# A change to a kernel

A Trainium2 kernel in raw Bass. Each change is traced through the code before it is run; then its result is given, and at the end why.

## The reference

~~~python
import numpy as np
import jax
import jax.numpy as jnp
def _softmax(x, axis=-1):
    return jax.nn.softmax(x, axis=axis)
def _gelu(x):
    return jax.nn.gelu(x, approximate=True)
def _silu(x):
    return jax.nn.silu(x)
def _sigmoid(x):
    return jax.nn.sigmoid(x)
def _layernorm(x, axis=-1, eps=1e-05):
    m = jnp.mean(x, axis=axis, keepdims=True)
    v = jnp.var(x, axis=axis, keepdims=True)
    return (x - m) / jnp.sqrt(v + eps)
def _scatter_add(tgt, idx, src, axis=0):
    return tgt.at[idx].add(src)
def _segment_sum(src, seg, n):
    return jax.ops.segment_sum(src, seg, n)
kernel_name = 'mk_rec_standalone_d1_rec_r8_17ae1a'
def setup_inputs(seed: int=0):
    np.random.seed(seed)
    _w = jnp.asarray
    def _rec_inputs():
        import jax
        import jax.numpy as jnp
        _rk = jax.random.key(seed)
        r_x = -0.000104943 + 0.999951 * jax.random.normal(jax.random.fold_in(_rk, 1), (1024, 24, 1024), jnp.float32)
        return r_x
    r_x = _rec_inputs()
    def _L0_rec_setup():
        import jax, jax.numpy as jnp
        import numpy as np
        B = 1024
        T = 24
        S = 1024
        key = jax.random.key(seed)
        k1, k2, k3, k4, k5 = jax.random.split(key, 5)
        x = jax.random.normal(k1, (B, T, S), dtype=jnp.float32)
        W1 = jax.random.normal(k2, (S, T), dtype=jnp.float32) * (1.0 / np.sqrt(T))
        b1 = jax.random.normal(k3, (S,), dtype=jnp.float32) * 0.01
        W2 = jax.random.normal(k4, (S, S), dtype=jnp.float32) * (1.0 / np.sqrt(S))
        b2 = jax.random.normal(k5, (S,), dtype=jnp.float32) * 0.01
        return {'x': x, 'W1': W1, 'b1': b1, 'W2': W2, 'b2': b2}
    _L0_rec_all = _L0_rec_setup()
    _L0_rec_in = {k: v for k, v in _L0_rec_all.items() if k in ('W1', 'b1', 'W2', 'b2')}
    del _L0_rec_all
    return {'r_x': r_x, 'L0_rec_W1': _L0_rec_in['W1'], 'L0_rec_b1': _L0_rec_in['b1'], 'L0_rec_W2': _L0_rec_in['W2'], 'L0_rec_b2': _L0_rec_in['b2']}
def reference(r_x, L0_rec_W1, L0_rec_b1, L0_rec_W2, L0_rec_b2):
    import jax
    import jax.numpy as jnp
    def _L0_rec_ref(x, W1, b1, W2, b2):
        import jax, jax.numpy as jnp
        import numpy as np
        B = 1024
        T = 24
        S = 1024
        h = jax.nn.sigmoid(jnp.einsum('bts,st->bs', x, W1) + b1)
        return h @ W2.T + b2
    y = _L0_rec_ref(r_x, L0_rec_W1, L0_rec_b1, L0_rec_W2, L0_rec_b2)
    return y
_drawn_inputs = setup_inputs
def setup_inputs(seed=0):
    import zlib
    import numpy as np
    out = dict(_drawn_inputs(seed))
    spreads = {}
    factors = {'L0_rec_b1': 8.0, 'L0_rec_b2': 3.149}
    for name, (base, spread) in spreads.items():
        noise = np.random.default_rng([zlib.crc32(name.encode()), seed]).standard_normal(out[name].shape)
        drawn = base * np.exp(spread * noise) if base else spread * noise
        out[name] = jnp.asarray(drawn.astype(out[name].dtype))
    for name, factor in factors.items():
        out[name] = (out[name] * factor).astype(out[name].dtype)
    return out
~~~

## The kernel

This version passes the check below. Lines that stand in the diff are not repeated here, as marked.

~~~python
from contextlib import ExitStack
import concourse.bass as bass
from concourse import mybir
F32 = mybir.dt.float32
F32R = mybir.dt.float32r
ALU = mybir.AluOpType
ACT = mybir.ActivationFunctionType
# ... lines 8 to 19 stand in the diff
    JT = BANK // P
    SC = S // P
# ... lines 22 to 62 stand in the diff
    with ExitStack() as ctx:
        def sb(name, shape, dt=F32):
            return ctx.enter_context(nc.sbuf_tensor(name, shape, dt))
        def sem(name):
            return ctx.enter_context(nc.semaphore(name))
        ring = sb("ring", [P, RING, JT, BANK])
        nat = sb("nat", [P, NATS, HALF, BANK])
# ... lines 70 to 79 stand in the diff
        w1 = sb("w1", [P, SC * T])
        b1row = sb("b1row", [SC, P])
        b1col = sb("b1col", [P, SC])
# ... lines 83 to 89 stand in the diff
        b1_loaded = sem("b1_loaded")
        b2_loaded = sem("b2_loaded")
        b2_zeroed = sem("b2_zeroed")
        b2_rounded = sem("b2_rounded")
        b2_ready = sem("b2_ready")
        ones_ready = sem("ones_ready")
        ident_zeroed = sem("ident_zeroed")
        ident_ready = sem("ident_ready")
        set_turned = sem("set_turned")
        set_kept = sem("set_kept")
        w2_turned = sem("w2_turned")
        w_hi_ready = sem("w_hi_ready")
        w_lo_ready = sem("w_lo_ready")
        unit_turned = sem("unit_turned")
        unit_added = sem("unit_added")
        nat_weighed = sem("nat_weighed")
        nat_added = sem("nat_added")
        h_ready = sem("h_ready")
        h_hi_ready = sem("h_hi_ready")
        h_lo_ready = sem("h_lo_ready")
        tail_hi = sem("tail_hi")
        tail_lo = sem("tail_lo")
# ... lines 112 to 132 stand in the diff
        ROWS = [(0, k) for k in range(NK0)] + [(1, k) for k in range(NK)] + [(0, k) for k in range(NK0, NK)]
        W2S = {14 + 3 * m if m < SC else 58 + 3 * (m - SC): m for m in range(OH * SC)}
        @block.sync
        def _(sp):
# ... lines 137 to 159 stand in the diff
                        sp.wait_ge(w2_turned, SC)
                        sp.dma_start(y[:, :, :], w2_v[1]).then_inc(w2_loaded[1], 16)
            for n in range(OUTS):
                j, cols = out_half(n)
# ... lines 164 to 188 stand in the diff
                    pe.wait_ge(w_lo_ready, SC)
                elif q >= 2:
                    pe.wait_ge(set_kept, q - 1)
                if q == 0:
                    pe.wait_ge(b1_loaded, 16)
                    pe.transpose(pbank[0][:, 0:SC], b1row[:, :], ident[0:SC, 0:SC]).then_inc(set_turned, 1)
                    return
                if q == 1:
                    pe.wait_ge(w1_loaded, 16)
                half, k = ROWS[q - 1]
                for a in range(4):
                    row = w1[:, bass.ds((half * 4 + a) * T + k, 1)].to_broadcast([P, P])
                    mm = pe.transpose(pbank[q % 2][:, a * P:(a + 1) * P], row, ident[:, :])
                mm.then_inc(set_turned, 1)
            def turn_w2(m):
                n, c = divmod(m, SC)
                if c == 0:
                    pe.wait_ge(w2_loaded[n], 16)
                    pe.wait_ge(set_kept, (EARLY, SETN)[n])
                if m >= 2:
                    pe.wait_ge(w_lo_ready, m - 1)
# ... lines 210 to 249 stand in the diff
                    mm.then_inc(out_summed, 1)
            pe.wait_ge(ident_ready, 1)
            for i in range(NS):
                for v in range(len(units[i])):
                    turn_unit(i, v)
                    if i == 0 and v in SETS:
# ... lines 256 to 293 stand in the diff
                    nc.vector.scalar_tensor_tensor(out=total, in0=bank, scalar=weight, in1=total,
                                                   op0=ALU.mult, op1=ALU.add).then_inc(unit_added, 1)
            def split_w2(m):
                n, c = divmod(m, SC)
                cols = slice(n * BANK, (n + 1) * BANK)
# ... lines 299 to 330 stand in the diff
            for p in (0, 32):
                act.dma_start(h[p:p + 1, 0:OH, :], b2.rearrange("(a h n) -> a h n", a=1, n=BANK)).then_inc(b2_loaded, 16)
            def keep_set(q):
                act.wait_ge(set_turned, q + 1)
                if q == 0:
                    nc.scalar.copy(b1col[:, :], pbank[0][:, 0:SC]).then_inc(set_kept, 1)
                    return
                half, k = ROWS[q - 1]
                nc.scalar.copy(w1all[:, k, half * BANK:(half + 1) * BANK], pbank[q % 2][:, :]).then_inc(set_kept, 1)
            def high_w2(m):
                n, c = divmod(m, SC)
                act.wait_ge(w2_turned, m + 1)
                nc.scalar.copy(w_hi[:, c, n * BANK:(n + 1) * BANK], pbank[m % 2][:, :]).then_inc(w_hi_ready, 1)
            act.wait_ge(b2_loaded, 32)
            act.wait_ge(b2_zeroed, 1)
            for p in (0, 32):
                nc.scalar.copy(b2x[p:p + 1, :].rearrange("a (h n) -> a h n", n=BANK),
                               h[p:p + 1, 0:OH, :]).then_inc(b2_rounded, 1)
            for q in range(EARLY):
                keep_set(q)
            for m in range(SC):
                high_w2(m)
            for q in range(EARLY, SETN):
# ... lines 354 to 388 stand in the diff
            pool.wait_ge(ident_zeroed, 1)
            nc.gpsimd.affine_select(out=ident[:, :], in_=ident[:, :], compare_op=ALU.not_equal, fill=1.0, base=0,
                                    pattern=[[-1, P]], channel_multiplier=1).then_inc(ident_ready, 1)
            nc.gpsimd.memset(b2x[:, :].bitcast(F32), 0.0).then_inc(b2_zeroed, 1)
            nc.gpsimd.memset(ones[:, :].bitcast(F32), 1.0).then_inc(ones_ready, 1)
            pool.wait_ge(ones_ready, 1)
            pool.wait_ge(b2_zeroed, 1)
            pool.wait_ge(b2_rounded, 2)
            low = b2x[32:33, :].rearrange("a (h n) -> a h n", n=BANK)
            nc.gpsimd.tensor_tensor(low, h[32:33, 0:OH, :], low.bitcast(F32), ALU.subtract).then_inc(b2_ready, 1)
# ... lines 399 to 430 stand in the diff
    import concourse.bacc as bacc
    from concourse.bass_utils import run_bass_kernel_spmd as run
    nc = bacc.Bacc("TRN2", target_bir_lowering=False, num_devices=1)
    arrays, args = {}, []
    for name in _INS:
        a = np.ascontiguousarray(inputs[name])
        arrays[f"in_{name}"] = a
        args.append(nc.dram_tensor(f"in_{name}", a.shape, mybir.dt.from_np(a.dtype), kind="ExternalInput").ap())
    rows, cols = inputs["r_x"].shape[0], inputs["L0_rec_W2"].shape[0]
    args.append(nc.dram_tensor("out_y", (rows, cols), F32, kind="ExternalOutput").ap())
    rec_kernel(nc, *args)
    r = run(nc, [arrays], core_ids=[0])
    return r.results[0]["out_y"]
~~~

## The check

Each version is built for the chip and then run in the instruction-level simulator with its race detector on. The run must end, and the outputs must be finite and agree with the reference within bounds. A version can fail by a data race, a semaphore race, a deadlock, NaN or inf, wrong values, a read of memory that it has not written, or a refusal by the build. The simulator fills memory that was never written with NaN and refuses most reads of bytes that still belong to an earlier tile. The race detector takes semaphore waits and drains, with what follows from them, as order. Queue order serves between TensorE's matmuls and transposes, except in the row-tile case below; on another engine it does not order a compute instruction's write after an earlier compute instruction's read, whatever the distance. It also counts as data races, when nothing orders them, two engines on one PSUM bank and 32-partition quadrant, reads included; two matmuls from different row tiles of one tiling mode into one bank and quadrant; and two Pool instructions in which different Q7 cores both read or both write the same 16 partitions, the cores being counted from each operand's start partition. A wait on an engine's compute instruction covers its earlier compute instructions. Most reads of SBUF or PSUM bytes last written under another tensor's name are refused, padding included.

## Change 1, to the kernel above

~~~diff
--- before.py
+++ after.py
@@ -8,12 +8,13 @@
 P = 128
 BANK = 512
 STAGES = (
-    (0, 0, 4, 4, (2, 3, 5, 7, 9, 11, 13, 15, 17, 18), "keep"),
-    (0, 4, 4, 6, (0, 2, 3, 5, 6, 8, 9, 11, 12, 14, 15, 17), "last"),
-    (4, 0, 3, 6, (0, 2, 3, 5, 6, 8, 9, 11, 12, 14, 15, 17), "keep"),
-    (4, 3, 3, 6, (0, 2, 3, 5, 6, 8, 9, 11, 12, 14, 15, 17), "add"),
-    (4, 6, 2, 6, (0, 2, 3, 5, 6, 8, 9, 11, 12, 13), "last"),
+    (0, 0, 4, 0, (2, 3, 5, 7, 9, 11, 13, 15, 17, 18), "keep"),
+    (0, 4, 6, 0, (0, 2, 3, 5, 6, 8, 9, 11, 12, 14, 15, 17), "last"),
+    (4, 0, 6, 6, (0, 2, 3, 5, 6, 8, 9, 11, 12, 14, 18, 20, 21, 23), "keep"),
+    (4, 4, 6, 10, (1, 3, 4, 6, 7, 9, 11, 13), "last"),
 )
+CUT = 2
+NC = 4
 def rec_kernel(nc, x, W1, b1, W2, b2, out):
     B, T, S = x.shape
     O = W2.shape[0]
@@ -22,41 +23,66 @@
     OH = O // BANK
     NS = len(STAGES)
     LAST = NS - 1
-    CMAX = 4
     RING = 5
     NATS = 6
     XBANKS = 6
+    REST = 12
     assert (B, T, S, O) == (2 * BANK, 24, 1024, 1024)
-    chunks = [s[2] for s in STAGES]
-    pools = [s[3] for s in STAGES]
+    pools = [s[2] for s in STAGES]
+    splits = [s[3] for s in STAGES]
     fate = [s[5] for s in STAGES]
     NK0, NK = pools[0], max(pools)
     HALF = JT // 2
+    halves = [[(0, CUT), (CUT, JT - CUT)] if r else [(0, JT)] for r in splits]
+    loads = [[(t, 0, JT) for t in range(pools[i], T - splits[i])] for i in range(NS)]
+    for i in range(NS):
+        loads[i] += [(t, *half) for half in halves[i] for t in range(T - splits[i], T) if splits[i]]
     units = []
     for i in range(NS):
-        order = [("x", t, c) for t in range(pools[i], T - 2) for c in range(chunks[i])]
-        order += [("n", 0, c) for c in range(chunks[i])]
-        order += [("x", t, c) for t in range(T - 2, T) for c in range(chunks[i])]
+        order = []
+        for t, row, n in loads[i]:
+            if t == T - 2:
+                order += [("n", 0, c, row, n) for c in range(NC)]
+            order += [("x", t, c, row, n) for c in range(NC)]
         units.append(order)
     first_unit = [sum(len(o) for o in units[:i]) for i in range(NS)]
     UNITS = sum(len(o) for o in units)
-    first_h = [sum(chunks[:i]) for i in range(NS)]
+    sums = [[(c, *half) for half in halves[i] for c in range(NC)] for i in range(NS)]
+    sums[LAST] = [(c, 0, CUT) for c in range(NC)] + [(c, j, 1) for j in range(CUT, JT) for c in range(NC)]
+    first_sum = [sum(len(o) for o in sums[:i]) for i in range(NS)]
+    TAIL = NC
     OUTS = OH * JT
     kept_at = [OUTS * sum(f == "keep" for f in fate[:i]) for i in range(NS)]
     added_at = [OUTS * sum(f != "keep" for f in fate[:i]) for i in range(NS)]
-    item_of, item_end = {}, []
+    SUBS = JT // min(CUT, JT - CUT)
+    held, use_end, signals = {}, [], {}
     for i in range(NS):
-        for t in range(pools[i], T):
-            item_of[i, t] = len(item_end)
-            item_end.append(first_unit[i] + units[i].index(("x", t, chunks[i] - 1)))
+        for v, (t, row, n) in enumerate(loads[i]):
+            if v and n < JT and loads[i][v - 1][2] == n and held[i, loads[i][v - 1][0], loads[i][v - 1][1]][1] + 2 <= JT // n:
+                sub = held[i, loads[i][v - 1][0], loads[i][v - 1][1]][1] + 1
+            else:
+                use_end.append(0)
+                sub = 0
+            use = len(use_end) - 1
+            signals[use % RING, sub] = signals.get((use % RING, sub), 0) + 16
+            held[i, t, row] = (use, sub, signals[use % RING, sub])
+            use_end[use] = first_unit[i] + units[i].index(("x", t, NC - 1, row, n))
     parts = [(i, k, f) for i in range(NS) for k in range(pools[i]) for f in range(2)]
     first_part = [2 * sum(pools[:i]) for i in range(NS)]
-    def sum_turned(i):
-        return first_unit[i] + units[i].index(("n", 0, chunks[i] - 1)) + 1
+    def sum_turned(i, f):
+        return first_unit[i] + max(v for v, u in enumerate(units[i])
+                                   if u[0] == "n" and u[3] < (f + 1) * HALF and u[3] + u[4] > f * HALF) + 1
     def sums_made(m):
         return m + 1 - 2 * (parts[m][0] + 1)
-    def chunk_end(i, c):
-        return first_unit[i] + max(v for v, u in enumerate(units[i]) if u[2] == c) + 1
+    def sum_end(i, p):
+        c, row, n = sums[i][p]
+        return first_unit[i] + max(v for v, u in enumerate(units[i]) if u[2] == c and u[3] <= row < u[3] + u[4]) + 1
+    def sum_of(i, c, j):
+        return max(p for p, (sc, row, n) in enumerate(sums[i]) if sc == c and row <= j < row + n)
+    def unit_before(i, v):
+        c, row, n = units[i][v][2:]
+        same = [w for w in range(v) if units[i][w][2] == c and units[i][w][3] < row + n and units[i][w][3] + units[i][w][4] > row]
+        return same[-1] if same else None
     x_v = x.rearrange("(j p) t s -> p j t s", p=P)
     out_v = out.rearrange("(j p) o -> p j o", p=P)
     w2_v = W2.rearrange("(h j p) s -> h p j s", p=P, j=JT)
@@ -70,10 +96,10 @@
         w_hi = sb("w_hi", [P, SC, O], F32R)
         w_lo = sb("w_lo", [P, SC, O], F32R)
         y = sb("y", [P, JT, O])
-        acc = sb("acc", [P, CMAX, BANK])
-        h = sb("h", [P, CMAX, BANK])
-        h_hi = sb("h_hi", [P, CMAX, BANK], F32R)
-        h_lo = sb("h_lo", [P, CMAX, BANK], F32R)
+        acc = sb("acc", [P, NC, BANK])
+        h = sb("h", [P, NC, BANK])
+        h_hi = sb("h_hi", [P, NC, BANK], F32R)
+        h_lo = sb("h_lo", [P, NC, BANK], F32R)
         w1all = sb("w1all", [P, NK, S])
         b2x = sb("b2x", [P, O], F32R)
         ones = sb("ones", [P, P], F32R)
@@ -83,7 +109,7 @@
         ident = sb("ident", [P, P])
         xbank = [ctx.enter_context(nc.psum_tensor(f"xbank{n}", [P, BANK], F32)) for n in range(XBANKS)]
         pbank = [ctx.enter_context(nc.psum_tensor(f"pbank{n}", [P, BANK], F32)) for n in range(2)]
-        x_loaded = [sem(f"x_loaded{n}") for n in range(RING)]
+        x_loaded = [[sem(f"x_loaded{n}_{k}") for k in range(SUBS)] for n in range(RING)]
         nat_loaded = [sem(f"nat_loaded{n}") for n in range(NATS)]
         w2_loaded = [sem(f"w2_loaded{n}") for n in range(OH)]
         w1_loaded = sem("w1_loaded")
@@ -112,21 +138,45 @@
         out_summed = sem("out_summed")
         part_kept = sem("part_kept")
         y_added = sem("y_added")
-        group_stored = sem("group_stored")
+        group_stored = [sem(f"group_stored{n}") for n in range(2)]
         stored = sem("stored")
         block = ctx.enter_context(nc.Block())
         def out_half(n):
             j, oh = divmod(n, OH)
             return j, slice(oh * BANK, (oh + 1) * BANK)
         def steps_of(i):
-            return 3 * chunks[i] + (fate[i] == "keep")
-        def steps_due(i, v):
-            steps = OUTS * steps_of(i - 1)
-            lead = 2 * chunks[i]
-            span = len(units[i]) * (4 if i < LAST else 3) // 5 - lead
-            return max(0, min(steps, -(-(v - lead + 1) * steps // span)))
-        def outs_due(i, v):
-            return steps_due(i, v) // steps_of(i - 1)
+            return 3 * NC + (fate[i] == "keep")
+        def part_end(i):
+            return first_unit[i] + max(v for v, u in enumerate(units[i]) if u[3] == 0) + 1
+        FIRST = OUTS * steps_of(0) + OUTS * steps_of(1)
+        AHEAD = 16
+        LATE = 8
+        HEAD = OH * CUT * steps_of(LAST)
+        STRETCHES = (
+            (OUTS * steps_of(0), first_unit[1] + 2 * NC, first_unit[1] + len(units[1]) * 4 // 5),
+            (OUTS * steps_of(1), first_unit[2] + 2 * NC, part_end(2) + NC),
+            (AHEAD, part_end(2) + 2 * NC, first_unit[3]),
+            (OUTS * steps_of(2) - AHEAD - LATE, first_unit[3], part_end(3)),
+            (LATE, part_end(3), part_end(3) + 2 * NC),
+            (HEAD - REST, part_end(3) + 2 * NC, UNITS),
+        )
+        tiles_to = [0]
+        for order in units:
+            for unit in order:
+                tiles_to.append(tiles_to[-1] + unit[4])
+        def steps_due(u):
+            due = 0
+            for steps, a, b in STRETCHES:
+                if u >= a:
+                    due += -(-steps * (tiles_to[min(u + 1, b)] - tiles_to[a]) // (tiles_to[b] - tiles_to[a]))
+            return due
+        def outs_due(u):
+            due, outs = steps_due(u), 0
+            while outs < (NS - 1) * OUTS + OH * CUT and steps_to(outs + 1) <= due:
+                outs += 1
+            return outs
+        def steps_to(outs):
+            return sum(steps_of(g // OUTS) for g in range(outs))
         EARLY, SETN = 1 + NK0, 1 + 2 * NK
         SETS = {4 + q: q for q in range(EARLY)}
         SETS.update({38 + 2 * q: EARLY + q for q in range(SETN - EARLY)})
@@ -137,23 +187,23 @@
             sp.dma_start(w1[:, :].rearrange("p (c t) -> p c t", t=T),
                          W1.rearrange("(c p) t -> p c t", p=P)).then_inc(w1_loaded, 16)
             m = 0
-            for i, (j0, c0, n, _, places, _) in enumerate(STAGES):
-                for at in range(T - pools[i]):
+            for i, (j0, c0, _, _, places, _) in enumerate(STAGES):
+                for at, (t, row, n) in enumerate(loads[i]):
                     if at in places:
                         s, k, f = parts[m]
                         if m >= NATS and parts[m - NATS][1] < pools[parts[m - NATS][0]] - 1:
                             sp.wait_ge(nat_added, sums_made(m - NATS + 2))
                         elif m >= NATS:
-                            sp.wait_ge(unit_turned, sum_turned(parts[m - NATS][0]))
-                        sj, sc, sn = STAGES[s][0] + HALF * f, STAGES[s][1], STAGES[s][2]
-                        sp.dma_start(nat[:, m % NATS, :, :sn * P],
-                                     x_v[:, sj:sj + HALF, k, sc * P:(sc + sn) * P]).then_inc(nat_loaded[m % NATS], 16)
+                            sp.wait_ge(unit_turned, sum_turned(parts[m - NATS][0], parts[m - NATS][2]))
+                        sj, sc = STAGES[s][0] + HALF * f, STAGES[s][1]
+                        sp.dma_start(nat[:, m % NATS, :, :],
+                                     x_v[:, sj:sj + HALF, k, sc * P:(sc + NC) * P]).then_inc(nat_loaded[m % NATS], 16)
                         m += 1
-                    q = item_of[i, pools[i] + at]
-                    if q >= RING:
-                        sp.wait_ge(unit_turned, item_end[q - RING] + 1)
-                    sp.dma_start(ring[:, q % RING, :, :n * P],
-                                 x_v[:, j0:j0 + JT, pools[i] + at, c0 * P:(c0 + n) * P]).then_inc(x_loaded[q % RING], 16)
+                    use, sub, _ = held[i, t, row]
+                    if use >= RING and sub == 0:
+                        sp.wait_ge(unit_turned, use_end[use - RING] + 1)
+                    sp.dma_start(ring[:, use % RING, sub * n:(sub + 1) * n, :],
+                                 x_v[:, j0 + row:j0 + row + n, t, c0 * P:(c0 + NC) * P]).then_inc(x_loaded[use % RING][sub], 16)
                     if i == 0 and at == 1:
                         sp.dma_start(y[:, :, :], w2_v[0]).then_inc(w2_loaded[0], 16)
                     if i == 0 and at == 13:
@@ -164,25 +214,28 @@
                 sp.wait_ge(y_added, added_at[LAST] + n + 1)
                 sp.dma_start(out_v[:, JT + j, cols], y[:, j, cols]).then_inc(stored, 16)
             sp.wait_ge(stored, 16 * OUTS)
-            sp.wait_ge(group_stored, 16 * JT)
+            sp.wait_ge(group_stored[0], 32)
+            sp.wait_ge(group_stored[1], 32)
         @block.tensor
         def _(pe):
             def turn_unit(i, v):
                 u = first_unit[i] + v
-                kind, t, c = units[i][v]
+                kind, t, c, row, n = units[i][v]
                 if u >= XBANKS:
                     pe.wait_ge(unit_added, u + 1 - XBANKS)
                 end = first_part[i] + 2 * pools[i]
-                if kind == "x" and c == 0:
-                    pe.wait_ge(x_loaded[item_of[i, t] % RING], 16 * (item_of[i, t] // RING + 1))
-                elif kind == "n" and c == 0:
-                    pe.wait_ge(nat_added, sums_made(end - 1))
-                for j in range(JT):
+                if kind == "x":
+                    use, sub, value = held[i, t, row]
+                    if c == 0:
+                        pe.wait_ge(x_loaded[use % RING][sub], value)
+                elif c == 0:
+                    pe.wait_ge(nat_added, sums_made(end - 2 + (row + n - 1) // HALF))
+                for a in range(n):
                     if kind == "x":
-                        tile = ring[:, item_of[i, t] % RING, j, c * P:(c + 1) * P]
+                        tile = ring[:, use % RING, sub * n + a, c * P:(c + 1) * P]
                     else:
-                        tile = nat[:, (end - 2 + j // HALF) % NATS, j % HALF, c * P:(c + 1) * P]
-                    mm = pe.transpose(xbank[u % XBANKS][:, j * P:(j + 1) * P], tile, ident[:, :])
+                        tile = nat[:, (end - 2 + (row + a) // HALF) % NATS, (row + a) % HALF, c * P:(c + 1) * P]
+                    mm = pe.transpose(xbank[u % XBANKS][:, a * P:(a + 1) * P], tile, ident[:, :])
                 mm.then_inc(unit_turned, 1)
             def turn_set(q):
                 if q == EARLY:
@@ -210,40 +263,43 @@
                 for j in range(JT):
                     mm = pe.transpose(pbank[m % 2][:, j * P:(j + 1) * P], y[:, j, c * P:(c + 1) * P], ident[:, :])
                 mm.then_inc(w2_turned, 1)
-            def product_step(i, k):
-                nch, per, bias = chunks[i], steps_of(i), int(fate[i] == "keep")
+            def product_step(step):
+                i = max(s for s in range(NS) if steps_to(OUTS * s) <= step)
+                per, bias = steps_of(i), int(fate[i] == "keep")
+                half = max(r for r, (row, _) in enumerate(halves[i]) if steps_to(OUTS * i) + OH * row * per <= step)
+                row = halves[i][half][0]
+                k = step - steps_to(OUTS * i) - OH * row * per
+                high = 2 * NC + bias
                 n, r = divmod(k, per)
-                high = 2 * nch + bias
                 if k < 2 * high:
                     n, r = divmod(k, high)
                 elif k < 2 * per:
-                    n, r = (k - 2 * high) // nch, high + (k - 2 * high) % nch
+                    n, r = (k - 2 * high) // NC, high + (k - 2 * high) % NC
+                first = n == 0
+                n += OH * row
                 j, cols = out_half(n)
                 if r == 0:
                     if i == 0 and n == 0:
                         pe.wait_ge(w_lo_ready, OH * SC)
                         pe.wait_ge(b2_ready, 1)
                         pe.wait_ge(ones_ready, 1)
-                    if n >= 2 and fate[i] == "keep":
-                        pe.wait_ge(part_kept, kept_at[i] + n - 1)
-                    if n >= 2 and fate[i] != "keep":
-                        pe.wait_ge(y_added, added_at[i] + n - 1)
-                    if n < 2 and i > 0 and fate[i - 1] == "keep":
-                        pe.wait_ge(part_kept, kept_at[i] - 1 + n)
-                    if n < 2 and i > 0 and fate[i - 1] != "keep":
-                        pe.wait_ge(y_added, added_at[i] - 1 + n)
+                    back, at = divmod(OUTS * i + n - 2, OUTS)
+                    if back >= 0 and fate[back] == "keep":
+                        pe.wait_ge(part_kept, kept_at[back] + at + 1)
+                    if back >= 0 and fate[back] != "keep":
+                        pe.wait_ge(y_added, added_at[back] + at + 1)
                 rows = slice(j * P, (j + 1) * P)
                 if r < bias:
                     pe.matmul(pbank[n % 2][:, :], ones[:, :], b2x[:, cols], start=True, stop=False)
                     return
                 if r < high:
                     c, a, w = (r - bias) // 2, h_hi, (w_hi, w_lo)[(r - bias) % 2]
-                    if n == 0:
-                        pe.wait_ge(h_hi_ready, first_h[i] + c + 1)
+                    if first:
+                        pe.wait_ge(h_hi_ready, first_sum[i] + sum_of(i, c, j) + 1)
                 else:
                     c, a, w = r - high, h_lo, w_hi
-                    if n == 0:
-                        pe.wait_ge(h_lo_ready, first_h[i] + c + 1)
+                    if first:
+                        pe.wait_ge(h_lo_ready, first_sum[i] + sum_of(i, c, j) + 1)
                 mm = pe.matmul(pbank[n % 2][:, :], a[:, c, rows], w[:, STAGES[i][1] + c, cols],
                                start=r == 0, stop=r == per - 1)
                 if r == per - 1:
@@ -256,38 +312,36 @@
                         turn_set(SETS[v])
                     if i == 0 and v in W2S:
                         turn_w2(W2S[v])
-                    if i > 0:
-                        for k in range(steps_due(i, v - 1) if v else 0, steps_due(i, v)):
-                            product_step(i - 1, k)
-            for c in range(chunks[LAST]):
-                for n in range(OUTS):
-                    j, cols = out_half(n)
-                    if c == 0 and n < 2:
-                        pe.wait_ge(y_added, added_at[LAST] - 1 + n)
-                    if c == 0 and n >= 2:
-                        pe.wait_ge(unit_added, UNITS - XBANKS + n - 2 + 1)
+                    for step in range(steps_due(first_unit[i] + v - 1), steps_due(first_unit[i] + v)):
+                        product_step(step)
+            for step in range(steps_due(UNITS - 1), steps_to(OUTS * LAST + OH * CUT)):
+                product_step(step)
+            for n in range(OH * CUT, OUTS):
+                j, cols = out_half(n)
+                bank = xbank[(UNITS + n - OH * CUT) % XBANKS]
+                pe.wait_ge(unit_added, UNITS - XBANKS + n - OH * CUT + 1)
+                for c in range(NC):
                     if n % OH == 0:
-                        pe.wait_ge(tail_lo, c * JT + j + 1)
-                    bank = pbank[n] if n < 2 else xbank[(UNITS + n - 2) % XBANKS]
+                        pe.wait_ge(tail_lo, sum_of(LAST, c, j) - TAIL + 1)
                     for k, (a, w) in enumerate(((h_hi, w_hi), (h_hi, w_lo), (h_lo, w_hi))):
                         mm = pe.matmul(bank[:, :], a[:, c, j * P:(j + 1) * P], w[:, STAGES[LAST][1] + c, cols],
-                                       start=c == 0 and k == 0, stop=c == chunks[LAST] - 1 and k == 2)
-                    if c == chunks[LAST] - 1:
-                        mm.then_inc(out_summed, 1)
+                                       start=c == 0 and k == 0, stop=c == NC - 1 and k == 2)
+                mm.then_inc(out_summed, 1)
         @block.vector
         def _(dve):
             def add_unit(i, v):
                 u = first_unit[i] + v
-                kind, t, c = units[i][v]
-                bank, total = xbank[u % XBANKS][:, :], acc[:, c, :]
+                kind, t, c, row, n = units[i][v]
+                bank, total = xbank[u % XBANKS][:, :n * P], acc[:, c, row * P:(row + n) * P]
                 weight = w1[:, bass.ds((STAGES[i][1] + c) * T + t, 1)]
                 dve.wait_ge(unit_turned, u + 1)
-                if v < chunks[i]:
-                    if i > 0 and c < chunks[i - 1]:
-                        dve.wait_ge(h_ready, first_h[i - 1] + c + 1)
+                before = unit_before(i, v)
+                if before is None:
+                    if i > 0:
+                        dve.wait_ge(h_ready, first_sum[i - 1] + sum_of(i - 1, c, JT - 1) + 1)
                     nc.vector.tensor_scalar(total, bank, weight, None, ALU.mult).then_inc(unit_added, 1)
                     return
-                dve.wait_ge(unit_added, u - chunks[i] + 1)
+                dve.wait_ge(unit_added, first_unit[i] + before + 1)
                 if kind == "n":
                     nc.vector.tensor_tensor(total, bank, total, ALU.add).then_inc(unit_added, 1)
                 else:
@@ -299,32 +353,47 @@
                 dve.wait_ge(w_hi_ready, m + 1)
                 nc.vector.tensor_tensor(w_lo[:, c, cols], pbank[m % 2][:, :], w_hi[:, c, cols].bitcast(F32),
                                         ALU.subtract).then_inc(w_lo_ready, 1)
+            def low_part(i, p):
+                c, row, n = sums[i][p]
+                rows = slice(row * P, (row + n) * P)
+                dve.wait_ge(h_hi_ready, first_sum[i] + p + 1)
+                nc.vector.tensor_tensor(h_lo[:, c, rows], h[:, c, rows], h_hi[:, c, rows].bitcast(F32),
+                                        ALU.subtract).then_inc(h_lo_ready, 1)
+            lows = {}
+            for i in range(NS):
+                if splits[i]:
+                    lows.update({part_end(i) + NC + 2 * c: (i, c) for c in range(NC)})
+                if i < LAST:
+                    lows.update({first_unit[i + 1] + NC + 2 * c: (i, len(sums[i]) - NC + c) for c in range(NC)})
             def add_out(i, n, bank):
                 j, cols = out_half(n)
                 dve.wait_ge(out_summed, OUTS * i + n + 1)
-                dve.wait_ge(part_kept, kept_at[i])
-                if i > 0 and fate[i - 1] == "add":
-                    dve.wait_ge(y_added, added_at[i - 1] + n + 1)
+                dve.wait_ge(part_kept, kept_at[i - 1] + n + 1)
                 nc.vector.tensor_tensor(y[:, j, cols], bank[:, :], y[:, j, cols], ALU.add).then_inc(y_added, 1)
             dve.wait_ge(w1_loaded, 16)
             for i in range(NS):
                 for v in range(len(units[i])):
+                    u = first_unit[i] + v
                     add_unit(i, v)
                     if i == 0 and v - 2 in W2S:
                         split_w2(W2S[v - 2])
-                    if i > 0 and fate[i - 1] != "keep" and v >= 2:
-                        for n in range(outs_due(i, v - 2), outs_due(i, v - 1)):
-                            add_out(i - 1, n, pbank[n % 2])
-            for c in range(chunks[LAST]):
-                for j in range(JT):
-                    rows = slice(j * P, (j + 1) * P)
-                    dve.wait_ge(h_ready, first_h[LAST] + c * JT + j + 1)
-                    nc.vector.tensor_copy(h_hi[:, c, rows], h[:, c, rows]).then_inc(tail_hi, 1)
-                    dve.wait_ge(tail_hi, c * JT + j + 1)
-                    nc.vector.tensor_tensor(h_lo[:, c, rows], h[:, c, rows], h_hi[:, c, rows].bitcast(F32),
-                                            ALU.subtract).then_inc(tail_lo, 1)
-            for n in range(OUTS):
-                add_out(LAST, n, pbank[n] if n < 2 else xbank[(UNITS + n - 2) % XBANKS])
+                    if u in lows:
+                        low_part(*lows[u])
+                    for g in range(outs_due(u - 2), outs_due(u - 1)):
+                        if fate[g // OUTS] != "keep":
+                            add_out(g // OUTS, g % OUTS, pbank[g % 2])
+            for p in range(TAIL, len(sums[LAST])):
+                c, j, _ = sums[LAST][p]
+                rows = slice(j * P, (j + 1) * P)
+                dve.wait_ge(h_ready, first_sum[LAST] + p + 1)
+                nc.vector.tensor_copy(h_hi[:, c, rows], h[:, c, rows]).then_inc(tail_hi, 1)
+                dve.wait_ge(tail_hi, p - TAIL + 1)
+                nc.vector.tensor_tensor(h_lo[:, c, rows], h[:, c, rows], h_hi[:, c, rows].bitcast(F32),
+                                        ALU.subtract).then_inc(tail_lo, 1)
+            for g in range(outs_due(UNITS - 2), OUTS * LAST + OH * CUT):
+                add_out(LAST, g - OUTS * LAST, pbank[g % 2])
+            for n in range(OH * CUT, OUTS):
+                add_out(LAST, n, xbank[(UNITS + n - OH * CUT) % XBANKS])
         @block.scalar
         def _(act):
             act.dma_start(b1row[:, :], b1.rearrange("(c p) -> c p", p=P)).then_inc(b1_loaded, 16)
@@ -354,35 +423,48 @@
                 keep_set(q)
             for m in range(SC, OH * SC):
                 high_w2(m)
-            def sigmoid(i, c, rows):
+            def keep_out(i, n):
+                j, cols = out_half(n)
+                if i == 2 and n == 0:
+                    act.wait_ge(group_stored[0], 32)
+                if i == 2 and n == OUTS // 2:
+                    act.wait_ge(group_stored[1], 32)
+                act.wait_ge(out_summed, OUTS * i + n + 1)
+                nc.scalar.copy(y[:, j, cols], pbank[n % 2][:, :]).then_inc(part_kept, 1)
+            def store_tile(j):
+                act.wait_ge(y_added, OH * (j + 1))
+                act.dma_start(out_v[:, j, :], y[:, j, :]).then_inc(group_stored[j // 2], 16)
+            def sigmoid(i, p):
+                c, row, n = sums[i][p]
+                rows = slice(row * P, (row + n) * P)
+                act.wait_ge(unit_added, sum_end(i, p))
                 nc.scalar.activation(h[:, c, rows], acc[:, c, rows], ACT.Sigmoid,
                                      bias=b1col[:, bass.ds(STAGES[i][1] + c, 1)]).then_inc(h_ready, 1)
+                if i < LAST or p < TAIL:
+                    act.wait_ge(h_ready, first_sum[i] + p + 1)
+                    nc.scalar.copy(h_hi[:, c, rows], h[:, c, rows]).then_inc(h_hi_ready, 1)
             act.wait_ge(set_kept, 1)
             act.wait_ge(b2_ready, 1)
+            kept = 0
             for i in range(NS):
-                if i > 0 and fate[i - 1] == "keep":
-                    for n in range(OUTS):
-                        j, cols = out_half(n)
-                        if i > 1 and n == 0:
-                            act.wait_ge(group_stored, 16 * JT)
-                        act.wait_ge(out_summed, OUTS * (i - 1) + n + 1)
-                        nc.scalar.copy(y[:, j, cols], pbank[n % 2][:, :]).then_inc(part_kept, 1)
-                if i == 2:
-                    for j in range(JT):
-                        act.wait_ge(y_added, OH * (j + 1))
-                        act.dma_start(out_v[:, j, :], y[:, j, :]).then_inc(group_stored, 16)
-                if i > 0:
-                    act.wait_ge(h_lo_ready, first_h[i])
-                    act.wait_ge(out_summed, OUTS * i)
-                for c in range(chunks[i]):
-                    act.wait_ge(unit_added, chunk_end(i, c))
-                    if i < LAST:
-                        sigmoid(i, c, slice(0, BANK))
-                        act.wait_ge(h_ready, first_h[i] + c + 1)
-                        nc.scalar.copy(h_hi[:, c, :], h[:, c, :]).then_inc(h_hi_ready, 1)
-                    else:
-                        for j in range(JT):
-                            sigmoid(i, c, slice(j * P, (j + 1) * P))
+                for half, (row, n) in enumerate(halves[i]):
+                    if i == 2 and half == 0:
+                        store_tile(0)
+                        store_tile(1)
+                    if i == 3 and half == 0:
+                        store_tile(2)
+                        store_tile(3)
+                    part = [p for p, s in enumerate(sums[i]) if row <= s[1] < row + n]
+                    outs = outs_due(sum_end(i, part[0]) - 1)
+                    for g in range(kept, outs):
+                        if fate[g // OUTS] == "keep":
+                            keep_out(g // OUTS, g % OUTS)
+                    kept = outs
+                    if i > 0:
+                        act.wait_ge(h_lo_ready, min(first_sum[i], first_sum[LAST]))
+                        act.wait_ge(out_summed, OUTS * (i - 1) + OH * (row + n))
+                    for p in part:
+                        sigmoid(i, p)
         @block.gpsimd
         def _(pool):
             nc.gpsimd.memset(ident[:, :], 0.0).then_inc(ident_zeroed, 1)
@@ -399,32 +481,24 @@
             pool.wait_ge(b2_ready, 1)
             def weigh(m):
                 i, k, f = parts[m]
-                _, c0, n, _, _, _ = STAGES[i]
-                row = w1all[:, k, c0 * P:(c0 + n) * P].unsqueeze(1).to_broadcast([P, HALF, n * P])
-                slot = nat[:, m % NATS, :, :n * P]
+                c0 = STAGES[i][1]
+                row = w1all[:, k, c0 * P:(c0 + NC) * P].unsqueeze(1).to_broadcast([P, HALF, NC * P])
+                slot = nat[:, m % NATS, :, :]
                 pool.wait_ge(nat_loaded[m % NATS], 16 * (m // NATS + 1))
                 if k == 0 and f == 0 and i < 3:
                     pool.wait_ge(set_kept, (EARLY, EARLY + NK, SETN)[i])
                 nc.gpsimd.tensor_tensor(slot, slot, row, ALU.mult).then_inc(nat_weighed, 1)
             def add_sum(m):
-                i, k, _ = parts[m]
-                n = STAGES[i][2]
-                slot = nat[:, m % NATS, :, :n * P]
+                k = parts[m][1]
+                slot = nat[:, m % NATS, :, :]
                 pool.wait_ge(nat_weighed, m + 1)
                 if k > 1:
                     pool.wait_ge(nat_added, sums_made(m - 2))
-                nc.gpsimd.tensor_tensor(slot, slot, nat[:, (m - 2) % NATS, :, :n * P], ALU.add).then_inc(nat_added, 1)
-            def low_parts(i):
-                for c in range(chunks[i]):
-                    pool.wait_ge(h_hi_ready, first_h[i] + c + 1)
-                    nc.gpsimd.tensor_tensor(h_lo[:, c, :], h[:, c, :], h_hi[:, c, :].bitcast(F32),
-                                            ALU.subtract).then_inc(h_lo_ready, 1)
-            for m, (i, k, f) in enumerate(parts):
+                nc.gpsimd.tensor_tensor(slot, slot, nat[:, (m - 2) % NATS, :, :], ALU.add).then_inc(nat_added, 1)
+            for m, (_, k, _) in enumerate(parts):
                 weigh(m)
                 if k > 0:
                     add_sum(m)
-                if i > 0 and k == 1 and f == 0:
-                    low_parts(i - 1)
 _INS = ["r_x", "L0_rec_W1", "L0_rec_b1", "L0_rec_W2", "L0_rec_b2"]
 def kernel(**inputs):
     import numpy as np
~~~

### Trace

1. Hunks in order.
- `STAGES`: four stages of four chunks; `splits` 0, 0, 6, 10; `CUT = 2`, `NC = 4`.
- Tables: `loads`, `halves`, `units` (each with row and count), `sums`, `held`/`signals`, `use_end`.
- Buffers: `acc`, `h`, `h_hi`, `h_lo` keep 4 chunks. `x_loaded` becomes ring slot by sub-slot, and `group_stored` becomes two semaphores.
- Schedule: `STRETCHES`, `steps_due(u)`, `outs_due(u)`.
- SP: half loads into ring sub-slots. PE: units of 2 or 4 tiles, `product_step(step)`, and a tail on `xbank`.
- DVE: takes `low_part` from Pool, places `add_out` by `outs_due`, new tail. ACT: `keep_out`, `store_tile`, `sigmoid` by half. Pool: `low_parts` removed.

2. Sizes by hand. Stage 0 has 20 loads, so 80 x units and 4 n units: 84. Stage 1 has 18 loads: 72 + 4 = 76. Stage 2 has 12 full loads and 12 halves, with n units twice: 96 + 8 = 104. Stage 3 has 8 full and 20 halves: 112 + 8 = 120. `first_unit` = 0, 84, 160, 264 and `UNITS` = 384. There are 8 + 12 + 12 + 12 = 44 parts, and the places number 10 + 12 + 14 + 8 = 44. `first_sum` = 0, 4, 8, 16. The counts agree.

3. Ring sub-slots: can a half load overwrite a live tile? `SUBS` is 2. In stage 2, t=18 opens a use at sub 0 and t=19 takes sub 1. The sixth half closes a pair, so rows 2-3 open a new use. Sub 0 waits `use_end[use - RING] + 1`, where `use_end` holds the last sub's last unit, and SP issues sub 1 after that wait. Each sub has its own semaphore and a cumulative value, and PE waits for that value at `c == 0`. Closed by `sp.wait_ge(unit_turned, use_end[use - RING] + 1)`.

4. Partial sums: does a half n unit read its nat slot too early? Rows 0-1 wait for `sums_made(end - 2)`, rows 2-3 for `sums_made(end - 1)`. SP's reuse of the slot waits `sum_turned(i, f)`: 228 for part 36 and 256 for part 37. Ordered.

5. `low_part` on DVE. `lows` keys: 88..94 (stage 0), 164..170 (stage 1), 240..246 and 268..274 (stage 2), 344..350 (stage 3). Could h_lo be overwritten under a matmul? Each waits for `h_hi_ready`, which ACT raises only after `act.wait_ge(out_summed, OUTS * (i - 1) + OH * (row + n))`. For stage 2 half 0 that is 12, covering tiles 0 and 1; half 1 waits 16; stage 3 waits 20 and 24. The same waits protect `h_hi`. `h` is protected by `h_lo_ready` 4, 8, 8 and 16. The new operands are SBUF fp32, as on Pool. Clean.

6. The y buffer. `keep_out(2, 0)` waits `group_stored[0]` at 32, after `store_tile(0)` and `store_tile(1)` have waited for y_added 2 and 4. `keep_out(2, 4)` waits `group_stored[1]`, whose stores ACT issues at the head of stage 3. No overlap is left.

7. The step schedule. `steps_of` = 13, 12, 13, 12. `part_end(2)` = 160 + 76 = 236 and `part_end(3)` = 264 + 76 = 340. The stretches are (104, 92, 144), (96, 168, 240), (16, 244, 264), (80, 264, 340), (8, 340, 348), (36, 348, 384). 304 steps are due before unit 348, which is `steps_to(24)`. From 348 on all units have n = 2, so `steps_due(u)` = 304 + (u - 347), one step a unit.

8. `outs_due` counts an output as finished at `steps_to(outs + 1)`, yet `product_step` interleaves the first two outputs of a half: all highs of both, then the lows. The first therefore finishes later than counted. Can a waiter block the PE units that carry the missing steps?

9. Stage 1, first output. It is counted at 12 steps but finishes on local step 19. `steps_due` grows by 12/7 a unit from 168, so it reaches 12 at unit 174, and DVE waits after `add_unit` of 175, with unit_added at 176. Step 19 is issued at unit 179, which waits for unit_added 174. PE passes; no block.

10. Stage 2, first output, read by ACT. `sum_end(2, 4)` = 261 and `outs_due(260)`: steps 200 + 14 = 214, at least 213, gives 17. So ACT waits for out_summed 17 before sigmoid half 1. That output finishes at step 221, issued with unit 267, which needs unit_added 262. DVE stops first at unit 264 for `h_ready` 13, with unit_added 264. PE proceeds.

11. Stage 3, first output. `steps_to(25)` = 304 + 12 = 316, and `steps_due(359)` = 304 + 36*24/72 = 316, so `outs_due(359)` = 25 while `outs_due(358)` = 24. At u = 360 DVE runs `add_unit`, bringing unit_added to 361, and then `add_out(3, 0, pbank[0])`, whose `dve.wait_ge(out_summed, OUTS * i + n + 1)` is out_summed >= 25.

12. When does PE raise it? Here bias is 0, `high` = 8 and `per` = 12. Local steps 0-15 are the highs of n=0 and n=1; 16-19 are the lows of n=0. `r == per - 1` falls on local step 19, step 323. `steps_due(366)` = 323 and `steps_due(367)` = 324, so step 323 is issued in unit 367, after `turn_unit`. That unit first does `pe.wait_ge(unit_added, u + 1 - XBANKS)` = 362. Only DVE raises unit_added, and DVE stands at 361.

13. Recheck for an off-by-one. Units 0..360 make 361 increments. PE passes unit 366 (needs 361) and there issues step 322, local 18, r = 10, which has no increment. Unit 367 needs unit 361 added, which DVE runs only after `add_out`. The cycle is closed and is set by counts, so timing cannot break it.

14. Remaining places: the tail uses `xbank` with `unit_added` waits and `tail_lo` up to 8. It is not reached.

15. Forecast: no race was found before unit 360. PE waits for unit_added 362 while DVE waits for out_summed 25, each on the other, on every schedule. The run is expected to stop in a deadlock.

Verdict before the run: it deadlocks (chance of passing: 4 in 100).

### Result

The version deadlocked.

~~~text
DeadlockException: Deadlock detected!
simulate(): machine quiescent with 19 timeline(s) still parked — deadlock:
  core 0 I-2540: parked on SemWait { wait: SyncWait { sync_type: semaphore, id: 133, ant_name: Some("unit_added"), wait_mode: sem_ge_imm, wait_value: Some(362), wait_reg: None }, receive_overhead_ns: 29 }
  core 0 I-298: parked on SemWait { wait: SyncWait { sync_type: semaphore, id: 143, ant_name: Some("y_added"), wait_mode: sem_ge_imm, wait_value: Some(9), wait_reg: None }, receive_overhead_ns: 0 }
  core 0 I-3865: parked on SemWait { wait: SyncWait { sync_type: semaphore, id: 141, ant_name: Some("out_summed"), wait_mode: sem_ge_imm, wait_value: Some(25), wait_reg: None }, receive_overhead_ns: 11 }
  core 0 I-4191: parked on SemWait { wait: SyncWait { sync_type: semaphore, id: 133, ant_name: Some("unit_added"), wait_mode: sem_ge_imm, wait_value: Some(381), wait_reg: None }, receive_overhead_ns: 8 }
[cut]
~~~

## Trying a fix

Steps 8 and 11 to 13 found it: the first message line is PE's `unit_added` 362, the third DVE's `out_summed` 25. A repair can make `outs_due` use completion steps, for every half's interleaved first output, which serves both waiters. The message is cut after four parked waits.

~~~diff
--- before.py
+++ after.py
@@ -173,7 +173,11 @@
         def outs_due(u):
             due, outs = steps_due(u), 0
-            while outs < (NS - 1) * OUTS + OH * CUT and steps_to(outs + 1) <= due:
+            while outs < (NS - 1) * OUTS + OH * CUT and out_end(outs) <= due:
                 outs += 1
             return outs
+        def out_end(g):
+            i, n = divmod(g, OUTS)
+            paired = n in [OH * row for row, _ in halves[i]]
+            return steps_to(g + 1) + (steps_of(i) - NC if paired else 0)
         def steps_to(outs):
             return sum(steps_of(g // OUTS) for g in range(outs))
~~~

The first output of stage 3 now counts at 304 + 20 = 324 steps, so DVE adds it after unit 368, while PE raises `out_summed` 25 in unit 367. Output 26 needs that addition only at step 328, in unit 372. ACT moves `keep_out(2, 0)` to stage 3, before PE's wait for it can close a cycle. The tail, never reached so far, remains the main risk; its counts agree by hand. Chance of passing: 86 in 100.

The patched version passed the check.

The run confirms that both waiters now pass and that the tail, not reached before, also holds; the patched version was not run on a chip. The patch cures the fault and adds no wait. It gives up some early placement: DVE's `add_out(1, 0, pbank[0])` moves from after unit 175 to after unit 180, its `add_out(3, 0, pbank[0])` moves from after unit 360 to after unit 368, and ACT's `keep_out(2, 0)` moves behind four sigmoids and two stores. No other printed place needs mending.

## Why change 1 failed

The rule is in the code's own waits: an in-order engine must not wait for an output whose remaining steps lie behind units that need an instruction which that same engine runs only after the wait. DVE waits one unit after the counted one, so with six banks PE may finish an output up to 7 units after its counted unit. Before the change the same early count lagged by 3 units and by 1, because steps were issued faster. The last stretch issues one a unit, and the lag became 8. A chip would hang as well: the waits depend on counts, not timing.

The trace in hindsight. The trace's forecast was right: step 8 raised the deciding suspicion, and steps 11 to 13 closed it. Steps 9 and 10 also hold on recount. The parked wait for unit_added 381 fits ACT at `sum_end(3, 4)`, and y_added 9 fits the first store on SP; both follow from the cycle. The first run got past the early counts of steps 9 and 10.

To carry over. When a change slows the rate at which interleaved work is issued between other units, recompute for each consumer the step that really raises its semaphore. Compare the lag in units with the bank slack that lets the producer run ahead of the waiting engine.
